# A change to a kernel

A Trainium2 kernel in raw Bass. Each change is traced through the code before it is run; then its result is given, and at the end why.

## The inputs

From the reference program:

~~~python
kernel_name = 'mk_adj_ffn_d1_adj_r2_6c1e4a'
~~~

The reference program's inputs, by name, type and shape:

~~~text
x: float32 [2048, 512]
adj: float32 [2048, 2048]
L0_gnn_W_seq: float32 [512, 512]
L0_gnn_a1: float32 [32]
L0_gnn_a2: float32 [32]
L0_gnn_W_out: float32 [512, 512]
L0_gnn_b_out: float32 [512]
L0_ffn_g1: float32 [512]
L0_ffn_w_qkv: float32 [512, 1536]
L0_ffn_w_o: float32 [512, 512]
L0_ffn_g2: float32 [512]
L0_ffn_w_router: float32 [512, 8]
L0_ffn_w1: float32 [8, 512, 1024]
L0_ffn_w2: float32 [8, 1024, 512]
~~~

## The kernel

This version passes the check below. Parts that the changes do not touch are left out, as marked.

~~~python
from contextlib import ExitStack
import concourse.bass as bass
import numpy as np
from concourse import mybir
F32 = mybir.dt.float32
F32R = mybir.dt.float32r
BF16 = mybir.dt.bfloat16
I32 = mybir.dt.int32
U32 = mybir.dt.uint32
ALU = mybir.AluOpType
ACT = mybir.ActivationFunctionType
AX = mybir.AxisListType.X
ds = bass.ds
P = 128
N, D = 2048, 512
T = N // P
KD = D // P
H, DH = 16, 32
# ... lines 19 to 21 left out
class Stage:
    def __init__(self, nc, name):
        self.nc, self.name, self.ctx = nc, name, ExitStack()
    def __enter__(self):
        self.ctx.__enter__()
        return self
    def __exit__(self, *a):
        return self.ctx.__exit__(*a)
    def sb(self, name, shape, dt=F32):
        return self.ctx.enter_context(self.nc.sbuf_tensor(f"{self.name}_{name}", shape, dt))
    def ps(self, name, shape, dt=F32):
        return self.ctx.enter_context(self.nc.psum_tensor(f"{self.name}_{name}", shape, dt))
class Link:
    def __init__(self, eng, sem):
        self.eng, self.sem, self.n = eng, sem, 0
    def __call__(self, ins):
        self.n += 1
        ins.then_inc(self.sem, 1)
        self.eng.wait_ge(self.sem, self.n)
    def restart(self):
        self.eng.sem_clear(self.sem)
        self.n = 0
def stage_sequence(nc, sem, keep, x, adj, w_seq, a1, a2):
    seq, adjT, s1, s2 = keep["seq"], keep["adjT"], keep["s1"], keep["s2"]
    with Stage(nc, "a") as st:
        X = keep["V"]
# ... lines 48 to 63 left out
        link, sd_ready, ve_ready = sem("a_link"), sem("a_sd_ready"), sem("a_ve_ready")
# ... lines 65 to 71 left out
        ident, ident_b = keep["ident"], keep["ident_b"]
# ... lines 73 to 75 left out
            def _(sp):
                xv = x.rearrange("(t p) d -> p t d", p=P)
                for c in range(4):
                    sp.dma_start(X[:, 4 * c:4 * c + 4, :], xv[:, 4 * c:4 * c + 4, :]).then_inc(x_in[c], 16)
                sp.dma_start(W[:, :, :], w_seq.rearrange("(k p) n -> p k n", p=P)).then_inc(w_in, 16)
                for a, dst in ((a1, arow[0]), (a2, arow[1])):
                    sp.dma_start(dst[:, :], a.partition_broadcast(P)).then_inc(a_in, 16)
                for t in range(T):
                    if t >= 2:
                        sp.wait_ge(adj_cast, t - 1)
                    sp.dma_start(adj_in[t % 2][:, :], adj[t * P:(t + 1) * P, :]).then_inc(adj_loaded[t % 2], 16)
            @block.gpsimd
            def _(pool):
                pool.memset(ident[:, :], 0.0).then_inc(consts, 1)
                pool.memset(ident_b[:, :], 0.0).then_inc(consts, 1)
                pool.wait_ge(consts, 2)
                for m in (ident, ident_b):
                    pool.affine_select(out=m[:, :], in_=m[:, :], compare_op=ALU.not_equal, fill=1.0,
                                       base=0, pattern=[[-1, P]], channel_multiplier=1).then_inc(consts, 1)
# ... lines 95 to 192 left out
def stage_factors(nc, sem, keep, uac_dram):
    s1, s2, ident = keep["s1"], keep["s2"], keep["ident"]
    fB, fD, bias, Dp = (keep[n] for n in ("B", "D", "bias", "Dp"))
    with Stage(nc, "f") as st:
# ... lines 197 to 200 left out
        M = st.sb("M", [P, H])
        sv, rest = st.sb("sv", [P, T, H]), st.sb("rest", [P, T, H])
        m = st.sb("m", [P, H, T])
        uac = st.sb("uac", [P, 3, H, T])
# ... lines 205 to 207 left out
        link, pm_ready, pmT, dg_ready, M_full = (sem("f_" + n) for n in ("link", "pm", "pmT", "dg", "M"))
# ... lines 209 to 241 left out
            def _(act):
                act.wait_ge(sv_ready, 1)
                act.activation(fD[:, :, :], sv[:, :, :], ACT.Exp, scale=ALPHA).then_inc(d_ready, 1)
                act.activation(fB[:, :, :], sv[:, :, :], ACT.Exp)
                act.wait_ge(ac_ready, 1)
                act.activation(uac[:, 1:3, :, :], uac[:, 1:3, :, :], ACT.Exp).then_inc(exp_done, 1)
            @block.tensor
            def _(pe):
                pe.wait_ge(pm_ready, 1)
                pe.transpose(p0[0:H, 0:P], pm[:, :], ident[:, :]).then_inc(pmT, 1)
                pe.wait_ge(link, 1)
                pe.wait_ge(dg_ready, 1)
                pe.matmul(p1[:, 0:H], ones[:, :], dg[:, :], start=True, stop=True).then_inc(M_full, 1)
                flat = uac[:, :, :, :].rearrange("p n h t -> p (n h t)")
                for n in range(6):
                    if n == 0:
                        pe.wait_ge(u_ready, 1)
                    if n == 2:
                        pe.wait_ge(exp_done, 1)
                    mm = pe.transpose(p2[:, n * P:(n + 1) * P], flat[:, n * P:(n + 1) * P], ident[:, :])
                mm.then_inc(turned, 1)
            @block.sync
            def _(sp):
                sp.wait_ge(rows_ready, 2)
                sp.dma_start(uac_dram.rearrange("n h (t q) -> (n h t) q", t=T).rearrange("(c r) q -> r c q", c=6),
                             rows[:, :, :]).then_inc(rows_out, 16)
                sp.wait_ge(rows_out, 16)
SPLITS = 3
TILE = 32
RELUS, MASKS = 2, 3
def stage_masks(nc, sem, keep, uac_dram, near_dram):
# ... lines 273 to 275 left out
    with Stage(nc, "m") as st:
# ... lines 277 to 280 left out
        R = work[:, :].rearrange("p (t c) -> p t c", t=T)
        U, V = st.sb("U", [P, BANK]), work[:, 0:BANK]
        S = [st.sb(f"S{i}", [P, T, SPLITS, C], BF16) for i in range(2)]
        neg = [st.sb(f"neg{i}", [P, T, SPLITS, DH], BF16) for i in range(2)]
# ... lines 285 to 291 stand in the diff
        crow = ub[1]
# ... lines 293 to 295 left out
        setup, link = sem("m_setup"), sem("m_link")
# ... lines 297 to 308 left out
        with nc.Block() as block:
            @block.gpsimd
            def _(pool):
                pool.memset(pick[:, :, :], 1.0).then_inc(setup, 1)
                pool.memset(pick3[:, :], 0.0).then_inc(setup, 1)
                pool.memset(dscale[:, :], 0.0).then_inc(setup, 1)
                for r in range(2):
                    pool.memset(den[r][:, :, :], 0.0).then_inc(setup, 1)
                pool.wait_ge(setup, 5)
                pool.affine_select(out=pick[:, :, :], in_=pick[:, :, :], compare_op=ALU.is_ge, fill=0.0, base=0,
                                   pattern=[[-TILE, 4], [0, TILE]], channel_multiplier=1).then_inc(setup, 1)
                for s in range(SPLITS):
                    pool.affine_select(out=pick3[:, :], in_=pick3[:, :], compare_op=ALU.not_equal, fill=1.0,
                                       base=-H * s, pattern=[[-1, H]], channel_multiplier=1).then_inc(setup, 1)
                    pool.wait_ge(setup, 7 + s)
                pool.affine_select(out=pick[:, :, :], in_=pick[:, :, :], compare_op=ALU.is_ge, fill=0.0, base=5,
                                   pattern=[[TILE, 4], [0, TILE]], channel_multiplier=-1).then_inc(setup, 1)
# ... lines 326 to 371 left out
            def _(act):
                for h in range(H):
                    act.wait_ge(u_in[h % 2], 16 * (h // 2) + 16)
                    for j in range(T):
                        n = h * T + j
                        if n >= RELUS:
                            act.wait_ge(mask_ready, n - RELUS + 1)
                        act.activation(step[n % RELUS][:, :], ub[h % 2][:, :], ACT.Relu, bias=bias[:, j, h:h + 1],
                                       scale=BIG).then_inc(step_ready, 1)
# ... lines 381 to 469 left out
            def _(pe):
# ... lines 471 to 489 left out
                for h in range(H):
# ... lines 491 to 519 left out
                    pe.sem_inc(full[r], 1)
                total(H - 1)
# ... lines 522 to 528 stand in the diff
    outs = lambda a, b: [("out", t) for t in range(a, b)]
    turns = lambda g: [("turn", t) for t in range(4 * g, 4 * g + 4)]
    both = lambda *pairs: [item for pair in pairs for item in pair]
# ... lines 532 to 540 left out
    with Stage(nc, "o") as st:
        Wo, Wq = st.sb("wo", [P, KD, D]), st.sb("wq", [P, KD, 3 * D])
        C, S = st.sb("cos", [P, N]), st.sb("sin", [P, N])
# ... lines 544 to 551 left out
        swap = [st.sb(f"swap{i}", [P, BANK]) for i in range(3)]
# ... lines 553 to 561 stand in the diff
        x_in = [sem(f"o_x_in{i}") for i in range(4)]
# ... lines 563 to 565 left out
        link, full, low_ready, exp_ready, ve_ready, sd_ready, xg_ready, t_full, t_ready = (
            sem("o_" + n) for n in ("link", "full", "low", "exp", "ve", "sd", "xg", "tf", "tr"))
        job_full, evicted, cos_done, rotated, hi_ready, parts_ready = (
            sem("o_" + n) for n in ("jf", "evicted", "cosd", "rotated", "hi", "parts"))
        sent = [sem(f"o_sent{i}") for i in range(2)]
        with nc.Block() as block:
# ... lines 572 to 600 left out
            def _(pool):
                def turn_cos(n):
                    m, g, c = QK[n]
                    pool.wait_ge(evicted, PLACE[("qk", n)] + 1)
                    if n >= 2:
# ... lines 606 to 613 stand in the diff
                    part = Wq[:, :, m * D:(m + 1) * D]
                    pool.tensor_tensor(part, part, gcol[:, :, None].to_broadcast([P, KD, D]), ALU.mult).then_inc(scaled[m], 1)
# ... lines 616 to 626 stand in the diff
                    act.wait_ge(rotated, n + 1)
                    if n >= 2:
                        act.wait_ge(sent[n % 2], 32 * (n // 2))
# ... lines 630 to 773 left out
def stage_attention(nc, sem, keep, parts_dram, o_dram):
    V, ident, ident_b = keep["V"], keep["ident"], keep["ident_b"]
    SCALE = float(DH) ** -0.5
    BIG = -1e30
    QUADS, G = H // 4, 4
# ... lines 779 to 787 left out
        mine = [("piece", p) for p in pieces(c)]
# ... lines 789 to 816 left out
    with Stage(nc, "t") as st:
        Q = st.sb("Q", [P, G, N], F32R)
        K = [st.sb(f"K{r}", [P, G, N], F32R) for r in range(2)]
        E = [st.sb(f"E{i}", [P, G, BANK]) for i in range(3)]
# ... lines 821 to 839 left out
        pv_done, den_done, o_copied, d_copied, entry_full, entry_read, m_ready, mT_ready, setup, link = (
            sem("t_" + n) for n in ("pv", "dend", "o_copied", "d_copied", "ef", "er", "m_ready", "mTr", "setup", "link"))
        o_sent = [sem(f"t_o_sent{i}") for i in range(2)]
        inverted, normed = sem("t_inverted"), sem("t_normed")
        with nc.Block() as block:
# ... lines 845 to 938 left out
            def _(act):
                for n in range(QUADS * NS):
                    q, s = divmod(n, NS)
                    c, kt, off = STEPS[s]
                    for z in range(2):
                        act.wait_ge(s_full[z], n + 1)
                        if n >= 3:
                            act.wait_ge(pv_done, n - 2)
                            act.wait_ge(summed[z], SUMS[(n - 3) // 2 + 1])
                        two = slice(2 * z, 2 * z + 2)
                        act.activation(E[n % 3][:, two, off:BANK], ps_s[:, two, off:BANK], ACT.Exp,
                                       scale=SCALE).then_inc(exp_done[z], 1)
                    if n >= 3 and (n - 3) % NS in END.values():
                        u = (n - 3) // NS * NC + STEPS[(n - 3) % NS][0]
                        denominators_out(act, u)
                denominators_out(act, QUADS * NC - 1)
            @block.vector
            def _(dve):
# ... lines 957 to 964 left out
                PARTS, WIDE = 4, BANK // 4
# ... lines 966 to 1028 left out
            def _(pe):
# ... lines 1030 to 1100 left out
                for q in range(QUADS):
                    for s in range(NS):
# ... lines 1103 to 1119 left out
                            denominators(n // 2 - 1)
# ... lines 1121 to 1127 stand in the diff
        oT = st.sb("oT", [P, KD, N])
# ... lines 1129 to 1138 left out
        o_in = [sem(f"r_o_in{c}") for c in range(NC)]
# ... lines 1140 to 1145 stand in the diff
            def _(sp):
                ov = o_dram.rearrange("(k p) n -> p k n", p=P)
# ... lines 1148 to 1151 left out
                sp.dma_start(W[:, :, :], w_o.rearrange("(k p) n -> p k n", p=P)).then_inc(w_in, 16)
                for c in range(1, NC):
                    load_o(c)
                sp.dma_start(grow[:, :], g2.partition_broadcast(P)).then_inc(g_in, 16)
# ... lines 1156 to 1164 stand in the diff
                    pool.wait_ge(y_ready, t + 1)
                    pool.tensor_tensor(X1[:, t, :], X1[:, t, :], Z[:, t, :], ALU.add).then_inc(res_ready, 1)
# ... lines 1167 to 1214 left out
            def _(dve):
# ... lines 1216 to 1235 left out
                dve.sem_inc(shifted, 1)
                dve.wait_ge(exp_done, 1)
                lk(dve.tensor_reduce(total[:, :, :], lg[:, :, :], AX, ALU.add))
# ... lines 1239 to 1246 stand in the diff
        G, sel, over, tie, tmp, slot = (st.sb(n, [P, T, E]) for n in ("G", "sel", "over", "tie", "tmp", "slot"))
        chosen = [st.sb(f"chosen{c}", [P, T, E]) for c in range(TOP)]
        best, place_of, weight, left = (st.sb(n, [P, T, E]) for n in ("best", "place_of", "weight", "left"))
        top = st.sb("top", [P, T, 1])
        keptb, hit = st.sb("keptb", [P, T, E], BF16), st.sb("hit", [P, T, E], BF16)
        GT, passed, line = st.sb("GT", [P, P]), st.sb("passed", [P, K, P], BF16), st.sb("line", [P, P])
        fold, same = st.sb("fold", [P, E]), st.sb("same", [P, T, E], BF16)
        number, count = st.sb("number", [P, K], I32), st.sb("count", [P, K], BF16)
# ... lines 1255 to 1273 stand in the diff
            @block.gpsimd
            def _(pool):
                for e in range(E):
                    pool.memset(place_of[:, :, e], float(E - e)).then_inc(setup, 1)
                for k in range(K):
# ... lines 1279 to 1300 stand in the diff
                wide = lambda a: a[:, :, :].to_broadcast([P, T, E])
                for c, value in enumerate((prob, left)):
# ... lines 1303 to 1307 left out
                    if c == 0:
                        lk(dve.scalar_tensor_tensor(left[:, :, :], chosen[0][:, :, :], -2.0, prob[:, :, :], ALU.mult, ALU.add))
# ... lines 1310 to 1315 stand in the diff
                lk(dve.tensor_copy(GT[:, :], ps_g[:, 0:P]))
                for n, bit in enumerate(BITS):
# ... lines 1318 to 1323 stand in the diff
                    dve.wait_ge(added, n + 1)
                    lk(dve.tensor_scalar(more[:, :], ps_c[:, 0:K], CAP - 0.5, None, ALU.is_gt))
                    with nc.allow_low_precision(reason="a count of at most three"):
                        lk(dve.tensor_reduce(steps[:, :], more[:, :], AX, ALU.add))
# ... lines 1328 to 1334 stand in the diff
                cut = ps_l[:, 0:P].rearrange("p (t e) -> p t e", e=E)
# ... lines 1336 to 1345 left out
                dve.wait_ge(placed, 1)
                lk(dve.tensor_tensor(tmp[:, :, :], ps_p[:, 0:T * E].rearrange("p (t e) -> p t e", e=E),
                                     room[:, None, :].to_broadcast([P, T, E]), ALU.is_lt))
                lk(dve.tensor_tensor(tie[:, :, :], tie[:, :, :], tmp[:, :, :], ALU.mult))
# ... lines 1350 to 1373 stand in the diff
                for n in range(len(BITS)):
                    pe.wait_ge(passed_ready, K * (n + 1))
                    pe.matmul(ps_c[:, 0:K], flat(same), count[:, :], start=True, stop=True).then_inc(added, 1)
# ... lines 1377 to 1380 left out
                for n in range(2):
                    pe.wait_ge(kept_ready, n + 1)
                    pe.matmul(ps_p[:, 0:T * E], before[:, :], flat(keptb), start=True, stop=False)
                    for t in range(T - 1):
                        mm = pe.matmul(ps_p[:, (t + 1) * E:T * E].rearrange("p (t e) -> p t e", e=E), onesb[:, :],
# ... lines 1386 to 1396 stand in the diff
        w2s = [st.sb(f"w2{n}", [P, FK, D], F32R) for n in ("h", "l")]
        xe = st.sb("xe", [P, ST, D])
# ... lines 1399 to 1408 stand in the diff
        h_full, h_high, h_ready = sem("e_hf"), sem("e_hh"), sem("e_hr")
        y_full, y_ready = sem("e_yf"), sem("e_yr")
        y_sent = [sem(f"e_ys{i}") for i in range(2)]
# ... lines 1412 to 1416 left out
        with nc.Block() as block:
            @block.sync
            def _(sp):
                def load(e, first=False):
                    if not first:
# ... lines 1422 to 1430 stand in the diff
                for e in range(1, EXPERTS):
# ... lines 1432 to 1442 stand in the diff
                    (w2r, w2s, w2c, w2_in, w2_used, w2_high, w2_ready))
# ... lines 1444 to 1453 left out
            def _(act):
# ... lines 1455 to 1463 left out
                def hidden(e):
                    for n in range(HN):
# ... lines 1466 to 1469 left out
                        act.activation(hT[0][:, f, half * HC:(half + 1) * HC], ps_h[n % 4][:, 0:HC], ACT.Relu).then_inc(h_high, 1)
                for e in range(EXPERTS):
                    inputs(e)
# ... lines 1473 to 1478 stand in the diff
                    dve.tensor_tensor(xT[1][:, :, s * P:(s + 1) * P],
                                      ps_t[s % 2][:, :].rearrange("p (k q) -> p k q", q=P), cut.bitcast(F32),
                                      ALU.subtract).then_inc(x_ready, 1)
                def hidden(e):
                    for n in range(HN):
# ... lines 1484 to 1488 left out
                        dve.scalar_tensor_tensor(hT[1][:, f, cut], ps_h[n % 4][:, 0:HC], 0.0,
                                                 hT[0][:, f, cut].bitcast(F32), ALU.max, ALU.subtract).then_inc(h_ready, 1)
                def output(e, s):
                    dve.wait_ge(y_full, e * ST + s + 1)
# ... lines 1493 to 1509 stand in the diff
            @block.tensor
# ... lines 1511 to 1519 stand in the diff
                        mm = pe.transpose(ps_t[s % 2][:, k * P:(k + 1) * P], xe[:, s, k * P:(k + 1) * P], ident[:, :])
                    mm.then_inc(x_full, 1)
                def hidden(e):
                    for n in range(HN):
                        f, half = n // 2, n % 2
                        if n == 0:
                            pe.wait_ge(x_ready, e * ST + ST)
                            pe.wait_ge(w1_ready, e * 4 + 4)
                        if n >= 4:
                            pe.wait_ge(h_ready, e * HN + n - 3)
                        elif e:
                            pe.wait_ge(h_ready, e * HN)
# ... lines 1532 to 1541 left out
                def outputs(e):
                    pe.wait_ge(h_ready, e * HN + HN)
                    pe.wait_ge(w2_ready, e * 4 + 4)
                    for s in range(ST):
# ... lines 1546 to 1550 left out
                        for f in range(FK):
                            for wp, hp in PARTS:
                                mm = pe.matmul(ps_y[s % 2][:, :], hT[hp][:, f, s * P:(s + 1) * P], w2s[wp][:, f, :],
# ... lines 1554 to 1610 stand in the diff
    cos = np.repeat(np.cos(angle).astype(np.float32).T, 2, axis=0)
    sin = np.repeat(np.sin(angle).astype(np.float32).T, 2, axis=0)
    sin[0::2] *= np.float32(-1.0)
    return {"cos": np.tile(cos, (4, 1)), "sin": np.tile(sin, (4, 1))}
def program(nc, ins, outs, scratch, upto=99):
    sems = {}
    ctx = ExitStack()
    with ctx:
        def sem(name):
            if name not in sems:
                sems[name] = nc.alloc_semaphore(name=name)
            return sems[name]
# ... lines 1623 to 1625 left out
            nc.all_engine_barrier()
# ... lines 1627 to 1634 stand in the diff
                keep["hT"] = rows[:, :].rearrange("p (t k q) -> p t k q", t=T, k=KD)
                with Stage(nc, "gat") as gat:
# ... lines 1637 to 1641 left out
                    with Stage(nc, "s12") as early:
                        keep["s1"], keep["s2"] = early.sb("s1", [P, T, H]), early.sb("s2", [P, T, H])
                        stage_sequence(nc, sem, keep, ins["x"], ins["adj"], ins["L0_gnn_W_seq"], ins["L0_gnn_a1"],
                                       ins["L0_gnn_a2"])
# ... lines 1646 to 1665 stand in the diff
# ... lines 1666 to 1670 left out
    ins = {n: nc.dram_tensor(f"in_{n}", a.shape, mybir.dt.from_np(a.dtype), kind="ExternalInput").ap()
           for n, a in arrays.items()}
    out = nc.dram_tensor("out", (N, D), F32, kind="ExternalOutput").ap()
    scratch = {n: nc.dram_tensor(f"scratch_{n}", shape, dt).ap() for n, (shape, dt) in SCRATCH.items()}
# ... lines 1675 to 1677 left out
~~~

## The check

Each version is built for the chip and then run in the instruction-level simulator with its race detector on. The run must end, and the outputs must be finite and agree with the reference within bounds. A version can fail by a data race, a semaphore race, a deadlock, NaN or inf, wrong values, a read of memory that it has not written, or a refusal by the build. The simulator fills memory that was never written with NaN and refuses most reads of bytes that still belong to an earlier tile.

## Change 1, to the kernel above

~~~diff
--- before.py
+++ after.py
@@ -285,7 +285,8 @@
         den = [st.sb(f"den{i}", [P, T, TILE], BF16) for i in range(2)]
         scale, dscale, near = st.sb("scale", [P, 2, BANK]), st.sb("dscale", [P, BANK]), st.sb("near", [P, BANK])
         dsum = st.sb("dsum", [P, BANK])
-        pick, pick3 = st.sb("pick", [P, 4, TILE]), st.sb("pick3", [SPLITS * H, H])
+        pick = keep["pick"]
+        pick3 = st.sb("pick3", [SPLITS * H, H])
         rec = dsum
         idle = S[1][0:SPLITS * H, :, :, :].rearrange("p t s c -> p (t s c)")
         gd = [idle[:, 2 * BANK * i:2 * BANK * (i + 1)].bitcast(F32) for i in range(2)]
@@ -522,7 +523,7 @@
 EXPERTS, FFN, TOP, CAP = 8, 1024, 2, 640
 ROWS = 3 * DH
 NC = N // BANK
-def stage_front(nc, sem, keep, x, w_out, b_out, g1, w_qkv, cos, sin, parts_dram, xe_dram):
+def stage_front(nc, sem, keep, x, w_out, b_out, g1, w_qkv, cos, sin, parts_dram):
     hT, V, X1, mv, inv, ident = (keep[n] for n in ("hT", "V", "X1", "mv", "inv", "ident"))
     BANKS = 4
     QK = [(m, g, c) for c in range(NC) for m in range(2) for g in range(KD)]
@@ -553,9 +554,6 @@
         spun = [st.sb(f"spun{i}", [P, BANK]) for i in range(2)]
         hi = [st.sb(f"hi{i}", [P, BANK], F32R) for i in range(2)]
         lo = [st.sb(f"lo{i}", [P, BANK], F32R) for i in range(2)]
-        zeros = st.sb("zeros", [P, 4 * D])
-        zeroed, cleared = sem("o_zeroed"), sem("o_cleared")
-        CLEARS = EXPERTS * CAP // (4 * P)
         ps_s = [st.ps(f"s{i}", [P, BANK]) for i in range(2)]
         ps_t = [st.ps(f"t{i}", [P, BANK]) for i in range(2)]
         ps = [st.ps(f"p{i}", [P, BANK]) for i in range(BANKS)]
@@ -606,8 +604,6 @@
                         pool.wait_ge(rotated, n - 1)
                     pool.tensor_tensor(spun[n % 2][:, :], raw[n % 2][:, :], C[:, c * BANK:(c + 1) * BANK],
                                        ALU.mult).then_inc(cos_done, 1)
-                pool.memset(zeros[:, :], 0.0).then_inc(zeroed, 1)
-                pool.wait_ge(zeroed, 1)
                 pool.wait_ge(g_in, 16 * KD)
                 for m in (2, 0, 1):
                     pool.wait_ge(wq_in[m], 16)
@@ -616,11 +612,6 @@
                 pool.wait_ge(cs_in, 32)
                 for n in range(len(QK)):
                     turn_cos(n)
-                    r = n - 18
-                    if 0 <= r < CLEARS:
-                        pool.dma_start(xe_dram[r * 4 * P:(r + 1) * 4 * P, :].rearrange("(p r) d -> p (r d)", r=4),
-                                       zeros[:, :]).then_inc(cleared, 16)
-                pool.wait_ge(cleared, 16 * CLEARS)
             @block.scalar
             def _(act):
                 def high(n):
@@ -1121,7 +1112,7 @@
                         values(n)
                     own, coming = coming, 0
                 denominators(QUADS * NS // 2 - 1)
-def stage_router(nc, sem, keep, w_o, g2, w_router, o_dram, res_dram):
+def stage_router(nc, sem, keep, w_o, g2, w_router, o_dram, z_dram, out):
     X1, Z, mv, rstd, prob, ident = (keep[n] for n in ("X1", "Z", "mv", "rstd", "prob", "ident"))
     with Stage(nc, "r") as st:
         W, Wr = st.sb("w", [P, KD, D]), st.sb("wr", [P, KD, EXPERTS])
@@ -1140,6 +1131,7 @@
         g_in, wr_in = sem("r_g_in"), sem("r_wr_in")
         w_in, link, full, y_ready, ms_ready, ve_ready, sd_ready, z_ready, zT_full, zT_ready = (
             sem("r_" + n) for n in ("w_in", "link", "full", "y", "ms", "ve", "sd", "z", "zTf", "zTr"))
+        z_out = sem("r_z_out")
         lg_full, res_ready, res_out, shifted, exp_done = (sem("r_" + n) for n in ("lg", "res", "res_out", "shift", "exp"))
         with nc.Block() as block:
             @block.sync
@@ -1156,9 +1148,14 @@
                 sp.dma_start(Wr[:, :, :], w_router.rearrange("(k p) n -> p k n", p=P)).then_inc(wr_in, 16)
                 for c in range(4):
                     sp.wait_ge(res_ready, 4 * c + 4)
-                    sp.dma_start(res_dram.rearrange("(t p) d -> p t d", p=P)[:, 4 * c:4 * c + 4, :],
+                    sp.dma_start(out.rearrange("(t p) d -> p t d", p=P)[:, 4 * c:4 * c + 4, :],
                                  X1[:, 4 * c:4 * c + 4, :]).then_inc(res_out, 16)
+                for c in range(4):
+                    sp.wait_ge(z_ready, 4 * c + 4)
+                    sp.dma_start(z_dram.rearrange("(t p) d -> p t d", p=P)[:, 4 * c:4 * c + 4, :],
+                                 Z[:, 4 * c:4 * c + 4, :]).then_inc(z_out, 16)
                 sp.wait_ge(res_out, 64)
+                sp.wait_ge(z_out, 64)
             @block.gpsimd
             def _(pool):
                 for t in range(T):
@@ -1239,8 +1236,8 @@
                 lk(dve.reciprocal(total[:, :, :], total[:, :, :]))
                 lk(dve.tensor_tensor(prob[:, :, :], lg[:, :, :], total[:, :, :].to_broadcast([P, T, EXPERTS]), ALU.mult))
 FAR = 1 << 20
-def stage_slots(nc, sem, keep, xe_dram):
-    Z, prob, gate, place = (keep[n] for n in ("Z", "prob", "gate", "place"))
+def stage_slots(nc, sem, keep):
+    prob, marks, column, tile = (keep[n] for n in ("prob", "marks", "column", "tile"))
     E, K = EXPERTS, 3
     ident = keep["ident"]
     with Stage(nc, "s") as st:
@@ -1255,19 +1252,17 @@
         thr, base, cand = st.sb("thr", [P, 1], I32), st.sb("base", [P, K], I32), st.sb("cand", [P, K], I32)
         more, steps = st.sb("more", [P, K], I32), st.sb("steps", [P, 1], I32)
         room = st.sb("room", [P, E])
-        first = st.sb("first", [P, E])
         onesb, before = st.sb("onesb", [P, P], BF16), st.sb("before", [P, P], BF16)
-        choice = st.sb("choice", [P, T, E])
-        kept = st.sb("kept", [P, T])
-        dest = st.sb("dest", [P, T])
-        index = st.sb("index", [P, 2, T], U32)
+        tok, toki = st.sb("tok", [P, T, 1]), st.sb("toki", [P, T], I32)
+        sloti, parti = st.sb("sloti", [P, E, T], I32), st.sb("parti", [P, 2, E, T], I32)
+        rest = st.sb("rest", [P, E, T])
         ps_c = st.ps("c", [P, BANK])
         ps_p = st.ps("p", [P, BANK])
         ps_g, ps_l = st.ps("g", [P, BANK]), st.ps("l", [P, BANK])
         G_ready, G_turned, same_ready, passed_ready, added, line_ready, line_turned = (
             sem("s_" + n) for n in ("G", "GT", "same", "passed", "added", "line", "lineT"))
-        setup, link, hit_ready, counted, kept_ready, placed, index_ready, scattered = (
-            sem("s_" + n) for n in ("setup", "link", "hit", "counted", "kept", "placed", "index", "scattered"))
+        setup, link, hit_ready, counted, kept_ready, placed, numbered = (
+            sem("s_" + n) for n in ("setup", "link", "hit", "counted", "kept", "placed", "numbered"))
         BITS = list(range(28, -1, -2))
         flat = lambda a: a[:, :, :].rearrange("p t e -> p (t e)")
         with nc.Block() as block:
@@ -1279,22 +1274,17 @@
                     pool.memset(number[:, k:k + 1], k + 1).then_inc(setup, 1)
                 pool.memset(onesb[:, :], 1.0).then_inc(setup, 1)
                 pool.memset(before[:, :], 1.0).then_inc(setup, 1)
-                for e in range(E):
-                    pool.memset(first[:, e:e + 1], float(e * CAP)).then_inc(setup, 1)
-                pool.wait_ge(setup, 2 + 2 * E + K)
+                pool.iota(toki[:, :], pattern=[[P, T]], base=0, channel_multiplier=1).then_inc(setup, 1)
+                pool.wait_ge(setup, 3 + E + K)
                 pool.affine_select(out=before[:, :], in_=before[:, :], compare_op=ALU.is_gt, fill=0.0,
                                    base=0, pattern=[[1, P]], channel_multiplier=-1).then_inc(setup, 1)
-                for c in range(TOP):
-                    pool.wait_ge(index_ready, c + 1)
-                    for t in range(T):
-                        pool.indirect_dma_start(out=xe_dram, out_offset=bass.IndirectOffsetOnAxis(ap=index[:, c, t:t + 1], axis=0),
-                                                in_=Z[:, t, :], in_offset=None, bounds_check=E * CAP - 1,
-                                                oob_is_err=False).then_inc(scattered, 16)
-                pool.wait_ge(scattered, 16 * TOP * T)
+                for t in range(T):
+                    pool.memset(marks[:, :, t, 1], float(t)).then_inc(numbered, 1)
+                pool.wait_ge(numbered, T)
             @block.vector
             def _(dve):
                 lk = Link(dve, link)
-                dve.wait_ge(setup, 3 + 2 * E + K)
+                dve.wait_ge(setup, 4 + E + K)
                 lk(dve.tensor_reduce(fold[:, :], ident[:, :].rearrange("p (t e) -> p e t", e=E), AX, ALU.add))
                 lk(dve.tensor_copy(same[:, :, :], fold[:, None, :].to_broadcast([P, T, E])))
                 dve.sem_inc(same_ready, 1)
@@ -1310,6 +1300,8 @@
                 lk(dve.tensor_tensor(sel[:, :, :], chosen[0][:, :, :], chosen[1][:, :, :], ALU.add))
                 lk(dve.tensor_tensor(G[:, :, :], prob[:, :, :], sel[:, :, :], ALU.mult))
                 dve.sem_inc(G_ready, 1)
+                lk(dve.tensor_copy(tok[:, :, 0], toki[:, :]))
+                lk(dve.tensor_copy(marks[:, :, :, 0], toki[:, 0:1, None].to_broadcast([P, E, T])))
                 lk(dve.memset(thr[:, :], 0))
                 dve.tensor_scalar(cand[:, :], number[:, :], BITS[0], None, ALU.logical_shift_left)
                 dve.wait_ge(G_turned, 1)
@@ -1318,6 +1310,9 @@
                     for k in range(K):
                         dve.tensor_scalar(passed[:, k, :], GT[:, :], cand[:, k:k + 1].bitcast(F32), None, ALU.is_ge, ALU.add,
                                           accum_out=count[:, k:k + 1]).then_inc(passed_ready, 1)
+                    if n:
+                        lk(dve.scalar_tensor_tensor(thr[:, :], steps[:, :], BITS[n - 1], thr[:, :],
+                                                    ALU.logical_shift_left, ALU.bitwise_or))
                     if n + 1 < len(BITS):
                         lk(dve.scalar_tensor_tensor(base[:, :], number[:, :], BITS[n + 1], thr[:, :].to_broadcast([P, K]),
                                                     ALU.logical_shift_left, ALU.bitwise_or))
@@ -1328,7 +1323,7 @@
                     if n + 1 < len(BITS):
                         lk(dve.scalar_tensor_tensor(cand[:, :], steps[:, :].to_broadcast([P, K]), bit, base[:, :],
                                                     ALU.logical_shift_left, ALU.bitwise_or))
-                    lk(dve.scalar_tensor_tensor(thr[:, :], steps[:, :], bit, thr[:, :], ALU.logical_shift_left, ALU.bitwise_or))
+                lk(dve.scalar_tensor_tensor(thr[:, :], steps[:, :], BITS[-1], thr[:, :], ALU.logical_shift_left, ALU.bitwise_or))
                 lk(dve.tensor_copy(line[:, :], thr[:, :].bitcast(F32).to_broadcast([P, P])))
                 dve.sem_inc(line_ready, 1)
                 dve.wait_ge(line_turned, 1)
@@ -1350,24 +1345,30 @@
                 lk(dve.tensor_tensor(over[:, :, :], over[:, :, :], tie[:, :, :], ALU.add))
                 lk(dve.tensor_copy(keptb[:, :, :], over[:, :, :]))
                 dve.sem_inc(kept_ready, 1)
+                dve.wait_ge(counted, 2)
+                lk(dve.tensor_reduce(room[:, :], ps_c[:, 0:T * E].rearrange("p (t e) -> p e t", e=E), AX, ALU.add))
+                lk(dve.tensor_tensor(tmp[:, :, :], tok[:, :, :].to_broadcast([P, T, E]),
+                                     room[:, None, :].to_broadcast([P, T, E]), ALU.add))
                 dve.wait_ge(placed, 2)
-                lk(dve.tensor_tensor(slot[:, :, :], ps_p[:, 0:T * E].rearrange("p (t e) -> p t e", e=E),
-                                     first[:, None, :].to_broadcast([P, T, E]), ALU.add))
-                for c in range(TOP):
-                    lk(dve.tensor_tensor(choice[:, :, :], chosen[c][:, :, :], over[:, :, :], ALU.mult))
-                    lk(dve.tensor_reduce(kept[:, :], choice[:, :, :], AX, ALU.add))
-                    lk(dve.tensor_tensor(tmp[:, :, :], choice[:, :, :], prob[:, :, :], ALU.mult))
-                    lk(dve.tensor_reduce(gate[:, c, :], tmp[:, :, :], AX, ALU.add))
-                    lk(dve.tensor_tensor(tmp[:, :, :], choice[:, :, :], slot[:, :, :], ALU.mult))
-                    lk(dve.tensor_reduce(dest[:, :], tmp[:, :, :], AX, ALU.add))
-                    dve.tensor_copy(place[:, c, :], dest[:, :])
-                    lk(dve.tensor_scalar(kept[:, :], kept[:, :], -float(FAR), float(FAR), ALU.mult, ALU.add))
-                    lk(dve.tensor_tensor(dest[:, :], dest[:, :], kept[:, :], ALU.add))
-                    lk(dve.tensor_copy(index[:, c, :], dest[:, :]))
-                    dve.sem_inc(index_ready, 1)
+                behind = ps_p[:, 0:T * E].rearrange("p (t e) -> p t e", e=E)
+                lk(dve.tensor_tensor(tmp[:, :, :], tmp[:, :, :], behind, ALU.subtract))
+                lk(dve.tensor_tensor(slot[:, :, :], behind, tmp[:, :, :], ALU.subtract))
+                lk(dve.tensor_tensor(slot[:, :, :], slot[:, :, :], over[:, :, :], ALU.mult))
+                lk(dve.tensor_tensor(slot[:, :, :], slot[:, :, :], tmp[:, :, :], ALU.add))
+                lk(dve.tensor_copy(sloti[:, :, :], slot[:, :, :].rearrange("p t e -> p e t")))
+                lk(dve.tensor_scalar(parti[:, 0, :, :], sloti[:, :, :], P - 1, None, ALU.bitwise_and))
+                lk(dve.tensor_scalar(parti[:, 1, :, :], sloti[:, :, :], 7, None, ALU.logical_shift_right))
+                dve.tensor_copy(column[:, :, :], parti[:, 0, :, :])
+                dve.tensor_copy(tile[:, :, :], parti[:, 1, :, :])
+                lk(dve.tensor_tensor(rest[:, :, :], prob[:, :, :].rearrange("p t e -> p e t"),
+                                     over[:, :, :].rearrange("p t e -> p e t"), ALU.mult))
+                for n in range(2, 5):
+                    lk(dve.tensor_copy(marks[:, :, :, n], rest[:, :, :]))
+                    if n < 4:
+                        lk(dve.tensor_tensor(rest[:, :, :], rest[:, :, :], marks[:, :, :, n], ALU.subtract))
             @block.tensor
             def _(pe):
-                pe.wait_ge(setup, 3 + 2 * E + K)
+                pe.wait_ge(setup, 4 + E + K)
                 pe.wait_ge(G_ready, 1)
                 pe.transpose(ps_g[:, 0:P], flat(G), ident[:, :]).then_inc(G_turned, 1)
                 pe.wait_ge(same_ready, 1)
@@ -1386,11 +1387,14 @@
                                        keptb[:, t:t + 1, :].to_broadcast([P, T - 1 - t, E]),
                                        start=False, stop=(t == T - 2))
                     mm.then_inc(placed, 1)
+                    if n == 1:
+                        pe.matmul(ps_c[:, 0:T * E], onesb[:, :], flat(keptb), start=True, stop=True).then_inc(counted, 1)
 FK = FFN // P
 ST = CAP // P
 HC = CAP // 2
-def stage_experts(nc, sem, keep, w1, w2, xe_dram, ye_dram):
-    ident = keep["ident"]
+def stage_experts(nc, sem, keep, w1, w2, z_dram, out):
+    ident, marks, column, tile = (keep[n] for n in ("ident", "marks", "column", "tile"))
+    MARKS = 5
     with Stage(nc, "e") as st:
         w1r, w2r = st.sb("w1r", [P, KD, FFN]), st.sb("w2r", [P, FK, D])
         w1s = [st.sb(f"w1{n}", [P, KD, FFN], F32R) for n in ("h", "l")]
@@ -1399,10 +1403,19 @@
         xT = [st.sb(f"xT{n}", [P, KD, CAP], F32R) for n in ("h", "l")]
         hT = [st.sb(f"hT{n}", [P, FK, CAP], F32R) for n in ("h", "l")]
         ye = [st.sb(f"ye{i}", [P, D]) for i in range(2)]
+        counti, countb = st.sb("counti", [P, P], I32), st.sb("countb", [P, P], BF16)
+        spot, mine = st.sb("spot", [P, T, P], BF16), st.sb("mine", [P, T, ST], BF16)
+        moved = st.sb("moved", [P, T, ST, MARKS], BF16)
+        line = st.sb("line", [P, ST, MARKS])
+        token = [st.sb(f"token{i}", [P, ST], U32) for i in range(3)]
+        gate = [st.sb(f"gate{i}", [P, ST]) for i in range(3)]
         ps_h = [st.ps(f"h{i}", [P, BANK]) for i in range(4)]
         ps_t = [st.ps(f"t{i}", [P, BANK]) for i in range(2)]
         ps_y = [st.ps(f"y{i}", [P, BANK]) for i in range(2)]
-        w1_in, w2_in, xe_in = sem("e_w1_in"), sem("e_w2_in"), sem("e_xe_in")
+        listed = ps_h[3][:, HC:HC + ST * MARKS]
+        w1_in, w2_in, marked, list_full, list_ready = (sem("e_" + n) for n in ("w1_in", "w2_in", "marked", "listf", "listr"))
+        counted, link = sem("e_counted"), sem("e_link")
+        xe_in = [sem(f"e_xe_in{i}") for i in range(ST)]
         w1_high, w1_ready, w2_high, w2_ready = (sem("e_" + n) for n in ("w1h", "w1r", "w2h", "w2r"))
         w1_used, w2_used = sem("e_w1_used"), sem("e_w2_used")
         x_full, x_high, x_ready = sem("e_xf"), sem("e_xh"), sem("e_xr")
@@ -1422,9 +1435,6 @@
                         sp.wait_ge(w1_ready, e * 4)
                     sp.dma_start(w1r[:, :, :], w1[ds(e, 1), :, :].rearrange("e (k p) f -> p (e k) f", p=P)).then_inc(w1_in, 16)
                     if not first:
-                        sp.wait_ge(x_full, e * ST)
-                    sp.dma_start(xe[:, :, :], xe_dram[ds(e * CAP, CAP), :].rearrange("(s p) d -> p s d", p=P)).then_inc(xe_in, 16)
-                    if not first:
                         sp.wait_ge(w2_ready, e * 4)
                     sp.dma_start(w2r[:, :, :], w2[ds(e, 1), :, :].rearrange("e (f p) d -> p (e f) d", p=P)).then_inc(w2_in, 16)
                 load(0, first=True)
@@ -1432,11 +1442,31 @@
                     load(e)
             @block.gpsimd
             def _(pool):
+                def gather(e):
+                    pool.wait_ge(list_ready, e + 1)
+                    if e:
+                        pool.wait_ge(x_full, e * ST)
+                    for s in range(ST):
+                        pool.indirect_dma_start(out=xe[:, s, :], out_offset=None, in_=z_dram,
+                                                in_offset=bass.IndirectOffsetOnAxis(ap=token[e % 3][:, s:s + 1], axis=0),
+                                                bounds_check=N - 1, oob_is_err=True).then_inc(xe_in[s], 16)
+                def add_rows(e, s):
+                    if s == 0 and e:
+                        pool.wait_ge(y_sent[0], 48 * e)
+                        pool.wait_ge(y_sent[1], 32 * e)
+                    pool.wait_ge(y_ready, e * ST + s + 1)
+                    pool.indirect_dma_start(out=out, out_offset=bass.IndirectOffsetOnAxis(ap=token[e % 3][:, s:s + 1], axis=0),
+                                            in_=ye[s % 2][:, :], in_offset=None, bounds_check=N - 1, oob_is_err=True,
+                                            compute_op=ALU.add).then_inc(y_sent[s % 2], 16)
+                pool.iota(counti[:, :], pattern=[[1, P]], base=0, channel_multiplier=0).then_inc(counted, 1)
+                gather(0)
                 for e in range(EXPERTS):
+                    if e + 1 < EXPERTS:
+                        gather(e + 1)
                     for s in range(ST):
-                        pool.wait_ge(y_ready, e * ST + s + 1)
-                        pool.dma_start(ye_dram[ds(e * CAP + s * P, P), :], ye[s % 2][:, :]).then_inc(y_sent[s % 2], 16)
-                        pool.wait_ge(y_sent[s % 2], e * (16 * (3 if s % 2 == 0 else 2)) + 16 * (s // 2 + 1))
+                        add_rows(e, s)
+                pool.wait_ge(y_sent[0], 48 * EXPERTS)
+                pool.wait_ge(y_sent[1], 32 * EXPERTS)
             def split_plan(eng, which, e, n, high):
                 raw, parts, cut, arrived, used, hs, rs = (
                     (w1r, w1s, w1c, w1_in, w1_used, w1_high, w1_ready) if which == 1 else
@@ -1473,6 +1503,26 @@
                     hidden(e)
             @block.vector
             def _(dve):
+                lk = Link(dve, link)
+                def mark(e):
+                    if e:
+                        dve.wait_ge(list_full, e)
+                    dve.tensor_tensor(spot[:, :, :], countb[:, None, :].to_broadcast([P, T, P]),
+                                      column[:, e, :, None].to_broadcast([P, T, P]), ALU.is_equal).then_inc(marked, 1)
+                    lk(dve.tensor_tensor(mine[:, :, :], countb[:, None, 0:ST].to_broadcast([P, T, ST]),
+                                         tile[:, e, :, None].to_broadcast([P, T, ST]), ALU.is_equal))
+                    for n in range(MARKS):
+                        dve.tensor_tensor(moved[:, :, :, n], mine[:, :, :],
+                                          marks[:, e, :, n:n + 1].to_broadcast([P, T, ST]), ALU.mult).then_inc(marked, 1)
+                def take_list(e):
+                    dve.wait_ge(list_full, e + 1)
+                    if e >= 3:
+                        dve.wait_ge(y_sent[0], 48 * (e - 2))
+                        dve.wait_ge(y_sent[1], 32 * (e - 2))
+                    lk(dve.tensor_copy(line[:, :, :], listed.rearrange("p (s n) -> p s n", s=ST)))
+                    dve.scalar_tensor_tensor(token[e % 3][:, :], line[:, :, 1], float(P), line[:, :, 0], ALU.mult, ALU.add).then_inc(list_ready, 1)
+                    lk(dve.tensor_tensor(gate[e % 3][:, :], line[:, :, 2], line[:, :, 3], ALU.add))
+                    lk(dve.tensor_tensor(gate[e % 3][:, :], gate[e % 3][:, :], line[:, :, 4], ALU.add))
                 def tokens(e, s):
                     dve.wait_ge(x_high, e * ST + s + 1)
                     cut = xT[0][:, :, s * P:(s + 1) * P]
@@ -1493,17 +1543,28 @@
                     sent = e * (16 * (3 if s % 2 == 0 else 2)) + 16 * (s // 2)
                     if sent:
                         dve.wait_ge(y_sent[s % 2], sent)
-                    dve.tensor_copy(ye[s % 2][:, :], ps_y[s % 2][:, :]).then_inc(y_ready, 1)
+                    dve.tensor_scalar(ye[s % 2][:, :], ps_y[s % 2][:, :], gate[e % 3][:, s:s + 1], None,
+                                      ALU.mult).then_inc(y_ready, 1)
+                dve.wait_ge(counted, 1)
+                lk(dve.tensor_copy(countb[:, :], counti[:, :]))
+                mark(0)
+                take_list(0)
+                mark(1)
                 for s in range(ST):
                     if s < 4:
                         split_plan(dve, 1, 0, s, False)
                     tokens(0, s)
+                take_list(1)
                 for e in range(EXPERTS):
                     hidden(e)
                     for s in range(ST):
                         if e + 1 < EXPERTS and s < 4:
                             split_plan(dve, 1, e + 1, s, False)
                         output(e, s)
+                        if s == 0 and e + 2 < EXPERTS:
+                            mark(e + 2)
+                        if s == 3 and e + 2 < EXPERTS:
+                            take_list(e + 2)
                         if e + 1 < EXPERTS:
                             for n in BEHIND[s]:
                                 tokens(e + 1, n)
@@ -1511,9 +1572,16 @@
             def _(pe):
                 pe.sem_inc(w1_used, 1)
                 pe.sem_inc(w2_used, 1)
+                def make_list(e):
+                    pe.wait_ge(marked, (1 + MARKS) * (e + 1))
+                    if e:
+                        pe.wait_ge(list_ready, e)
+                    for t in range(T):
+                        mm = pe.matmul(listed, spot[:, t, :], moved[:, t, :, :].rearrange("p s n -> p (s n)"),
+                                       start=(t == 0), stop=(t == T - 1))
+                    mm.then_inc(list_full, 1)
                 def turn(e, s):
-                    if s == 0:
-                        pe.wait_ge(xe_in, e * 16 + 16)
+                    pe.wait_ge(xe_in[s], e * 16 + 16)
                     if e * ST + s >= 2:
                         pe.wait_ge(x_ready, e * ST + s - 1 if s >= 2 else e * ST)
                     for k in range(KD):
@@ -1554,57 +1622,20 @@
                                                start=(m == 0), stop=(m == 3 * FK - 1))
                                 m += 1
                         mm.then_inc(y_full, 1)
+                        if s == 2 and e + 2 < EXPERTS:
+                            make_list(e + 2)
                         if e + 1 < EXPERTS:
                             for n in BEHIND[s]:
                                 turn(e + 1, n)
                     pe.wait_ge(y_full, e * ST + ST)
                     pe.sem_inc(w2_used, 1)
+                make_list(0)
+                make_list(1)
                 for s in range(ST):
                     turn(0, s)
                 for e in range(EXPERTS):
                     hidden(e)
                     outputs(e)
-def stage_combine(nc, sem, keep, res_dram, ye_dram, out):
-    gate, place = keep["gate"], keep["place"]
-    R = 4
-    with Stage(nc, "c") as st:
-        base = st.sb("base", [P, T, D])
-        part = [[st.sb(f"part{i}{c}", [P, D]) for c in range(TOP)] for i in range(R)]
-        base_in = [sem(f"c_base_in{i}") for i in range(4)]
-        got = [sem(f"c_got{i}") for i in range(R)]
-        link, used, done, sent = (sem("c_" + n) for n in ("link", "used", "done", "sent"))
-        rv = res_dram.rearrange("(t p) d -> p t d", p=P)
-        ov = out.rearrange("(t p) d -> p t d", p=P)
-        with nc.Block() as block:
-            @block.sync
-            def _(sp):
-                for c in range(4):
-                    sp.dma_start(base[:, 4 * c:4 * c + 4, :], rv[:, 4 * c:4 * c + 4, :]).then_inc(base_in[c], 16)
-                for t in range(0, T, 2):
-                    sp.wait_ge(done, t + 2)
-                    sp.dma_start(ov[:, t:t + 2, :], base[:, t:t + 2, :]).then_inc(sent, 16)
-                sp.wait_ge(sent, 16 * T // 2)
-            @block.gpsimd
-            def _(pool):
-                for t in range(T):
-                    if t >= R:
-                        pool.wait_ge(used, t - R + 1)
-                    for c in range(TOP):
-                        pool.indirect_dma_start(out=part[t % R][c][:, :], out_offset=None, in_=ye_dram,
-                                                in_offset=bass.IndirectOffsetOnAxis(ap=place[:, c, t:t + 1], axis=0),
-                                                bounds_check=EXPERTS * CAP - 1, oob_is_err=False).then_inc(got[t % R], 16)
-            @block.vector
-            def _(dve):
-                lk = Link(dve, link)
-                for t in range(T):
-                    if t % 4 == 0:
-                        dve.wait_ge(base_in[t // 4], 16)
-                    dve.wait_ge(got[t % R], 32 * (t // R + 1))
-                    for c in range(TOP):
-                        lk(dve.scalar_tensor_tensor(base[:, t, :], part[t % R][c][:, :], gate[:, c, t:t + 1],
-                                                    base[:, t, :], ALU.mult, ALU.add))
-                    dve.sem_inc(used, 1)
-                    dve.sem_inc(done, 1)
 def constants():
     theta = (10000.0 ** (-2.0 * (np.arange(DH // 2) / DH))).astype(np.float32)
     angle = np.arange(N, dtype=np.float32)[:, None] * theta[None, :]
@@ -1627,8 +1658,10 @@
         keep = {"consts_ready": sem("consts_ready")}
         with Stage(nc, "all") as whole:
             keep["ident"], keep["ident_b"] = whole.sb("ident", [P, P]), whole.sb("ident_b", [P, P], BF16)
-            keep["prob"] = whole.sb("prob", [P, T, EXPERTS])
-            keep["gate"], keep["place"] = whole.sb("gate", [P, TOP, T]), whole.sb("place", [P, TOP, T], U32)
+            space = whole.sb("marks", [P, EXPERTS * T * 5], BF16)
+            keep["marks"] = space[:, :].rearrange("p (e t n) -> p e t n", e=EXPERTS, t=T)
+            keep["pick"] = space[:, 0:8 * 32].bitcast(F32).rearrange("p (c d) -> p c d", c=4)
+            keep["column"], keep["tile"] = (whole.sb(n, [P, EXPERTS, T], BF16) for n in ("column", "tile"))
             with Stage(nc, "k") as k:
                 rows = k.sb("rows", [P, T * D])
                 keep["V"] = keep["Z"] = rows[:, :].rearrange("p (t d) -> p t d", t=T)
@@ -1646,20 +1679,18 @@
                         stage_factors(nc, sem, keep, scratch["uac"])
                     stage_masks(nc, sem, keep, scratch["uac"], scratch["near"])
                 recycle()
-                keep["X1"] = k.sb("X1", [P, T, D])
+                keep["X1"], keep["prob"] = k.sb("X1", [P, T, D]), k.sb("prob", [P, T, EXPERTS])
                 keep["mv"], keep["inv"] = k.sb("mv", [P, T, 2]), k.sb("inv", [P, 2, T])
                 keep["rstd"] = keep["inv"][:, 0, :]
                 stage_front(nc, sem, keep, ins["x"], ins["L0_gnn_W_out"], ins["L0_gnn_b_out"], ins["L0_ffn_g1"],
-                            ins["L0_ffn_w_qkv"], ins["cos"], ins["sin"], scratch["parts"], scratch["xe"])
+                            ins["L0_ffn_w_qkv"], ins["cos"], ins["sin"], scratch["parts"])
                 stage_attention(nc, sem, keep, scratch["parts"], scratch["o"])
                 recycle()
                 stage_router(nc, sem, keep, ins["L0_ffn_w_o"], ins["L0_ffn_g2"], ins["L0_ffn_w_router"],
-                             scratch["o"], scratch["res"])
-                stage_slots(nc, sem, keep, scratch["xe"])
-            stage_experts(nc, sem, keep, ins["L0_ffn_w1"], ins["L0_ffn_w2"], scratch["xe"], scratch["ye"])
-            stage_combine(nc, sem, keep, scratch["res"], scratch["ye"], outs[0])
-SCRATCH = {"uac": ((3, H, N), F32), "near": ((H, N), F32), "parts": ((4, D, N), F32), "o": ((D, N), F32), "res": ((N, D), F32),
-           "xe": ((EXPERTS * CAP, D), F32), "ye": ((EXPERTS * CAP, D), F32)}
+                             scratch["o"], scratch["z"], outs[0])
+                stage_slots(nc, sem, keep)
+            stage_experts(nc, sem, keep, ins["L0_ffn_w1"], ins["L0_ffn_w2"], scratch["z"], outs[0])
+SCRATCH = {"uac": ((3, H, N), F32), "near": ((H, N), F32), "parts": ((4, D, N), F32), "o": ((D, N), F32), "z": ((N, D), F32)}
 NAMES = ["x", "adj", "L0_gnn_W_seq", "L0_gnn_a1", "L0_gnn_a2", "L0_gnn_W_out", "L0_gnn_b_out", "L0_ffn_g1",
          "L0_ffn_w_qkv", "L0_ffn_w_o", "L0_ffn_g2", "L0_ffn_w_router", "L0_ffn_w1", "L0_ffn_w2"]
 def kernel(**inputs):
~~~

### Trace

1. The diff, in order.
   - Masks: `pick` becomes a view of `keep["marks"]`.
   - Front: `zeros`, `zeroed`, `cleared` and the xe_dram clears go.
   - Router: X1 goes to `out`, and Z goes to `z_dram` on `z_out`.
   - Slots: `tok`, `toki`, `sloti`, `parti` and `rest` are added, setup counts change, the scatter goes, the `thr` update moves, and a second `counted` matmul writes ps_c.
   - Experts: token lists are built in `listed` (ps_h[3] columns 320:345), rows are gathered into `xe`, and `out` receives accumulating scatters.
   - Combine goes, `prob` moves into stage k, and SCRATCH shrinks.

2. `pick`: is the view the right size? `space` is [128, 640] BF16. `space[:, 0:256]` bitcast to F32 is 128 words, or 4 x 32. The memset and selects write it in masks. All five mark fields are rewritten in slots: field 0 by DVE, field 1 by Pool over 16 trips, fields 2 to 4 by DVE. No unwritten field remains.

3. Router. `z_out` gets four increments of 16 and `sp.wait_ge(z_out, 64)` holds the end; `res_out` likewise. The line that increments `z_ready` is left out, and no printed line changes Z after it. The `out` and `z_dram` writes have landed before experts.

4. Setup: E=8, K=3. Increments are 8 + 3 + 1 + 1 + iota 1 = 14 = 3+E+K. The select makes 15 = 4+E+K, which DVE and PE await. `numbered` reaches 16, as awaited. Pool's field 1 and DVE's field 0 are different 2-byte elements of each five.

5. Moved `thr`. At n=0 base uses thr=0. At n=1 thr takes steps<<BITS[0] before base is formed, and before `steps` is overwritten. At n=14 it takes BITS[13], and the line after the loop takes BITS[14]. Each base sees the same thr as before.

6. Slots. PE waits for kept_ready 2, finishes ps_p, then writes ps_c; DVE reads ps_c after counted 2. Earlier DVE reads of ps_c precede the kept_ready signal. `tmp` = token + total - behind. A kept token gets `behind`, any other gets `tmp`. The result is a permutation of 0..2047, kept tokens first, and capacity bounds them to 640. So slots 0..639 are each filled once by distinct tokens. Column 0..127, tile 0..15 and the token parts are exact in BF16. The gate is split into three BF16 terms, each subtraction behind `lk`. Each subtraction and `slot` operation has only one PSUM tensor input.

7. List arithmetic. `spot` is [P, 16, 128] and `moved` is [P, 16, 5, 5], so each matmul gives [128, 25] over 16 accumulations. Row q and group s hold slot 128s+q. Token = field1*128 + field0, at most 2047. Unkept fillers have gate 0.

8. List semaphores. mark(e) adds 6 to `marked`; PE waits for 6, 12, ..., 48. mark(1) waits for list_full 1 before reusing `spot` and `moved`. make_list(1) waits for list_ready 1, which follows the copy out of `listed`. Middle trip e=3: mark(5) waits for list_full 5, make_list(5) for marked 36 and list_ready 5, take_list(5) for list_full 6 and y_sent 144/96, covering experts 0..2. Last, e=5 builds list 7. Is there a cycle? Start order is mark(0), make_list(0), take_list(0), mark(1), make_list(1), with gather(0) on list_ready 1. No backward dependency appears.

9. Gathers. gather(1) waits for list_ready 2 and x_full 5; gather(7) waits for 8 and 35. PE waits on a separate `xe_in[s]` at 16(e+1), so two gathers never share one count. Buffer token[e%3] is rewritten for e+3 only after y_sent 48(e+1) and 32(e+1).

10. Accumulation. Can two adds lose a row? Inside an expert the rows are distinct by step 6. Between experts Pool waits for y_sent[0] 48e and y_sent[1] 32e. At e=1 these are 48 and 32, exactly three and two completed DMAs. The Trainium skill's DMA page warns that nothing protects an accumulate's destination from another access in flight, so this wait matters; it is present. Can one semaphore have two adds in flight? DVE waits for 16 before filling ye[0] at s=2 and 32 at s=4, so adds sharing it are consecutive. The final waits are 384 and 256.

11. Bank ps_h[3] is shared between `listed` and hidden n=3. In outputs(e), PE has waited for h_ready 8-style totals, e*HN+HN, so the hidden readers are finished before make_list(e+2). Does a later hidden(e+1) wait for take_list(e+2)? Its x_ready wait covers that if a token trip follows s=3's take_list; `BEHIND` is left out.

12. The first trip is different. DVE runs `tokens(0, s)` for all s, then `take_list(1)`. PE's hidden(0) waits for x_ready 5 and w1_ready 4, both produced before take_list(1). Its n=3 group writes columns 0:320 of the bank that DVE reads at 320:345. No printed wait orders them. The bytes are disjoint. In time, DVE's read comes immediately after x_ready 5 with list_full 2 already met, while PE must finish groups 0, 1 and 2 first, each many matmuls. The Trainium skill's PSUM page describes the collision as simultaneous access to a bank and quadrant, so the read is expected to be over. A checker judging bank order by semaphores alone would object. Group clearing does not erase list data either, only written bits.

13. Space. Experts: 98304 weights + 10240 + 20480 + 40960 + 4096 + about 6044 new + 2560 kept = about 182.7 KB, well under 208 KiB. PSUM stays at eight banks. Masks gain a net 512 bytes and attention 1536; their totals cannot be formed.

14. Forecast. Values, counts, buffers and accumulation close. The riskiest new access is take_list(1) reading ps_h[3] beside hidden(0) n=3: byte-disjoint and separated by three matmul groups, but not by a semaphore. For the `out` adds, `pool.wait_ge(y_sent[0], 48 * e)` with its partner is the closing line. A pass is likelier, with a bank conflict as the main alternative.

Verdict before the run: it passes the check (chance of passing: 66 in 100).

### Result

The version failed with a data race.

~~~text
PsumBankConflict: PSUM bank conflict (core 0): PE WRITE(e_h3) and the earlier DVE READ(e_h3) both use PSUM bank 3, partitions 0-31, and nothing orders them: the earlier instruction is DVE instruction #2091 and engine PE is only synchronized with DVE instructions through #2090.
Prior Instruction I-25526 : DVE TensorCopy wait:S[e_listf]>=2 out=[dt.float32@e_line_set:[[25, 128], [1, 25]]] in=[dt.float32@e_h3_set+320:[[512, 128], [1, 25]]]  update:S[e_link]++1
Current Instruction I-26314 :  PE Matmult out=[dt.float32@e_h3_set:[[512, 128], [1, 320]]] in=[dt.float32r@e_xTh_set+320:[[2560, 128], [1, 320]], dt.float32r@e_w1h_set+128:[[4096, 128], [1, 128]]] start_tensor_calc=True stop_tensor_calc=False tile_size=(128, 128) tile_position=(0, 0) 
~~~

## Trying a fix

Step 12 already found this: DVE instruction #2091, the `e_line` copy behind `e_listf` >= 2, reads `e_h3`+320 in bank 3, while the 320-column matmul writes it; PE is synchronized only through #2090. PE needs `list_ready` 2, and e+2 in later experts, before n=3.

~~~diff
--- before.py
+++ after.py
@@ -1594,4 +1594,6 @@
                             pe.wait_ge(x_ready, e * ST + ST)
                             pe.wait_ge(w1_ready, e * 4 + 4)
+                        if n == 3:
+                            pe.wait_ge(list_ready, min(e + 2, EXPERTS))
                         if n >= 4:
                             pe.wait_ge(h_ready, e * HN + n - 3)
~~~

`list_ready` rises to e+2 only after the linked copy in `take_list(e + 1)`, so the n=3 matmul is ordered behind the read for every expert. `make_list(e + 1)` and the needed output groups precede `hidden(e)`, and the count ends at 8, so no cycle appears. The remaining risk is a hidden fault, chiefly the checker's treatment of accumulating scatters into `out` that overlap in flight within an expert. Chance of passing: 82 in 100.

The patched version passed the check.

The pass confirms the order on `ps_h[3]` under the check; the patched version was not run on a chip. It cures the fault, giving up the possible overlap of `take_list(1)` with the n=3 group. The "e+2 in later experts" written before the patch fails at e=7: no `take_list(8)` exists, `list_ready` ends at 8, and the patch's `min` makes the wait one for 8, already met at e=6. Whether experts 1 to 6 needed it rests on `BEHIND`, left out.

## Why change 1 failed

The deciding rule is the message's: two engines on one PSUM bank and quadrant need an order, even for disjoint bytes. Before the change, in the printed lines, only `hidden` used `ps_h[3]`. `listed` added a reader outside `h_ready`. On a chip a collision needs overlap in time; three matmul groups come first, so it looks unlikely, but nothing excludes it; not run.

The trace in hindsight. Step 12 found the exact pair and wrote "No printed wait orders them", then closed it with "the read is expected to be over". It took elapsed time for order. The check names a race detector, and step 12 even said that such a checker "would object", yet step 14 ranked a pass higher. An order missing from the semaphores should have outranked the timing estimate.

Step 11 left the later experts conditional on `BEHIND`. For e=0 that was not needed: `tokens(0, s)` stands wholly before `take_list(1)`. Its phrase "8-style totals" is meaningless; the wait is `e * HN + HN`.

The remaining counts hold on recounting: `marked` 6 per expert, y_sent 48 and 32, 6044 new bytes, and 182,684 bytes for the summed expert buffers.

To carry over. When a new result is placed in spare columns of a PSUM bank that another group uses, find what orders each access to that bank and quadrant before the next one by another engine, in both directions and on the first trip too. Disjoint bytes and estimated time do not supply that order.
